# A change to a kernel

A Trainium2 kernel in raw Bass. Each change is traced through the code before it is run; then its result is given, and at the end why.

## The inputs

From the reference program:

~~~python
kernel_name = 'mk_audio_tower_d1_tok_aud1d512_r4_2ed2b3'
~~~

The reference program's inputs, by name, type and shape:

~~~text
x: float32 [64, 5000]
L0_tok_weight: float32 [16, 5000, 128]
L0_tok_bias: float32 [16, 128]
L0_tok_mask: float32 [5000, 128]
L0_attn_W_dq: float32 [128, 64]
L0_attn_W_uq: float32 [64, 128]
L0_attn_W_qr: float32 [64, 16]
L0_attn_W_dkv: float32 [128, 85]
L0_attn_W_ukv: float32 [85, 256]
L0_attn_W_kr: float32 [128, 16]
L0_attn_W_o: float32 [128, 128]
L0_attn_q_ln_g: float32 [64]
L0_attn_q_ln_b: float32 [64]
L0_attn_kv_ln_g: float32 [85]
L0_attn_kv_ln_b: float32 [85]
L0_ffn_gate_w: float32 [64, 128]
L0_ffn_w1: float32 [64, 128, 64]
L0_ffn_w3: float32 [64, 128, 64]
L0_ffn_w2: float32 [64, 64, 128]
L0_ffn_sw1: float32 [128, 128]
L0_ffn_sw3: float32 [128, 128]
L0_ffn_sw2: float32 [128, 128]
~~~

## The kernel

This version passes the check below. Parts that the changes do not touch are left out, as marked.

~~~python
import math
from contextlib import ExitStack
from itertools import islice
import numpy as np
import concourse.bass as bass
from concourse import mybir
ALU = mybir.AluOpType
ACT = mybir.ActivationFunctionType
AX = mybir.AxisListType
F32 = mybir.dt.float32
BF16 = mybir.dt.bfloat16
U32 = mybir.dt.uint32
I32 = mybir.dt.int32
P = 128
B, S, G, D = 64, 16, 5000, 128
NCH = 2 * B * (S // 2) // P
GC = G // P
GREM = G - GC * P
UC = GC // 3
UNITS = 6
RING = 2 * UNITS
NH, DH, R = 8, 16, 2
DK = DH + R
QP, KVP, RD = D // 2, 2 * D // 3, D // 8
E, H = 64, 64
SLOTS, SLOTS2 = 64, 32
NCH1 = 6
ROWS = (E * SLOTS, E * SLOTS2)
PAIRS = E // 2
PG = 4
GROUPS1, GROUPS = ROWS[0] // (PG * P), sum(ROWS) // (PG * P)
STEPS_B, STEPS_C = 2, 4
STORED_EARLY = 2
ROUTE_SCALE = 2.5
CAP = 256
LEAD = 3
HELD, SPLIT = 4, 6
POOL_SHARE = (2, 2, 2)
VECTOR_SHARE = (2, 1, 1, 1, 1)
QUARTERS = ((0, HELD), (HELD, SPLIT), (SPLIT, 10), (10, UC))
EPS = 1e-5
NEG = -3.0e38
SCALE = 1.0 / math.sqrt(DK)
FAR = 100000.0
C_ID, C_IOTA, C_COS, C_SIN, C_PAR, C_W = 0, 128, 192, 208, 224, 226
C_QKV = 2 * P
M_BEFORE, M_UPTO, M_SAME, M_W = 0, P, 2 * P, 3 * P
def EXPERTS(g):
    slots = SLOTS if g < GROUPS1 else SLOTS2
    count = PG * P // slots
    return (g if g < GROUPS1 else g - GROUPS1) * count, count, slots
def X_BANK(i):
    return (0, 1, 3, 4, 6)[i]
def T_BANK(g):
    return (0, 2)[g % 2]
def U_BANK(g):
    return (1, 5)[g % 2]
def M_BANK(g):
    return (3, 4)[g % 2]
def Y_BANK(g):
    return 7 if g < GROUPS1 else (7, 6)[g % 2]
def MASK_BANK(t):
    return (5, 7, 2)[t]
def MID_TILE(g):
    return g % 2 + (0 if g < STEPS_C else 4 if g < GROUPS1 else 2)
def shape_constants():
    c = np.zeros((P, C_W), np.float32)
    c[:, C_ID:C_ID + P] = np.eye(P)
    c[:, C_IOTA:C_IOTA + E] = np.arange(E)
    c[:, C_COS:C_COS + S] = np.cos(np.arange(S))
    c[:, C_SIN:C_SIN + S] = np.sin(np.arange(S))
    c[:, C_PAR:C_PAR + 2] = np.arange(P)[:, None] // SLOTS == np.arange(2)[None]
    return c
def order_masks():
    half, batch = np.arange(P) // B, np.arange(P) % B
    m = np.zeros((P, M_W), np.float32)
    m[:, M_BEFORE:M_BEFORE + P] = batch[:, None] < batch[None, :]
    m[:, M_UPTO:M_UPTO + P] = batch[:, None] <= batch[None, :]
    m[:, M_SAME:M_SAME + P] = batch[:, None] * 2 + half[:, None] < batch[None, :] * 2 + half[None, :]
    return m
def tower_kernel(nc, x, tok_w, tok_b, tok_mask, W_dq, W_uq, W_qr, W_dkv, W_ukv, W_kr, W_o,
                 q_ln_g, q_ln_b, kv_ln_g, kv_ln_b, gate_w, w1, w3, w2, sw1, sw3, sw2, consts, masks, out):
    with ExitStack() as ctx:
        def sb(name, shape, dt=F32):
            return ctx.enter_context(nc.sbuf_tensor(name, shape, dt))
        def sem(name):
            return ctx.enter_context(nc.semaphore(name))
        xs_dram, ys_dram = ([nc.dram_tensor(f"expert_{name}_{r + 1}", (ROWS[r], D), F32, kind="Internal").ap()
                             for r in range(2)] for name in ("inputs", "outputs"))
        bank = [ctx.enter_context(nc.psum_tensor(f"bank{i}", [P, 512], F32)) for i in range(8)]
        ring = sb("ring", [P, RING * UC * D])
        mask = sb("mask", [P, GC * D])
        w13 = sb("w13", [P, E, 2, H])
        w2p = sb("w2p", [P, PAIRS, D])
        xT = sb("xT", [P, GC * B])
        xrem = sb("xrem", [P, B])
# ... lines 97 to 106 left out
        wkr = sb("wkr", [P, S, R, NH])
        wqr = sb("wqr", [P, S, R, NH])
        half = sb("half", [P, 2])
        hres = sb("hres", [P, NCH, D])
        xf = sb("xf", [P, NCH, D])
        xfT = sb("xfT", [P, NCH * P])
        xnT = sb("xnT", [P, P])
        oT = sb("oT", [P, P])
        stats = sb("stats", [P, 4, 6])
        mv = sb("mv", [P, 4, 2])
        rstd = sb("rstd", [P, 4])
# ... lines 118 to 120 left out
        kcat = sb("kcat", [P, S, NH, DK])
        vcat = sb("vcat", [P, S, D])
        qcat = sb("qcat", [P, NH, DK])
        prod = sb("prod", [P, S * NH * DK])
# ... lines 125 to 128 left out
        topi = sb("topi", [P, NCH, 8], U32)
# ... lines 130 to 133 left out
        flag_i = sb("flag_i", [P, 1], I32)
        rank = sb("rank", [P, 2])
        slot = sb("slot", [P, NCH, 2])
        far = sb("far", [P, 2])
        s_idx = sb("scatter_index", [P, NCH, 2], U32)
        g_idx = sb("gather_index", [P, NCH, 2], U32)
        wrem = w2p[0:GREM + 1, 0:S, :]
        def ring_view(a, n):
            return ring[:, a:a + n]
# ... lines 143 to 157 left out
        xn = qkn[:, 0:D]
# ... lines 159 to 164 left out
        f_sil = ring_view(3072, 2 * H).rearrange("p (a h) -> p a h", h=H)
        f_mid = ring_view(3328, 2 * H)
        f_midT = ring_view(3584, P)
        raw, o_raw = bank[6][:, 0:S * NH], bank[6][:, P:P + D]
        ident = cst[:, C_ID:C_ID + P]
        iota = cst[:, C_IOTA:C_IOTA + E]
        s_x, s_cst, s_rem, s_mrem = sem("x_in"), sem("cst_in"), sem("rem_in"), sem("mrem_in")
        s_pw, s_qw, s_tw, s_sw = sem("proj_w_in"), sem("qkv_w_in"), sem("turned_w_in"), sem("shared_w_in")
# ... lines 173 to 178 left out
        s_xTp, s_xTs, s_wTp, s_wT, s_rope = (sem("x_transposed"), sem("xT_copied"), sem("w_transposed"),
                                             sem("wT_copied"), sem("rope_turned"))
        s_masked, s_pmask, s_remm, s_tok = sem("piece_masked"), sem("unit_masked_pool"), sem("rem_masked"), sem("third_summed")
        s_held = sem("mask_held")
        s_hres = sem("h_kept")
        s_var_h, s_var_qk, s_var_h2 = sem("variance_h"), sem("variance_qk"), sem("variance_h2")
        s_rstd_h, s_rstd_qk, s_rstd_h2 = sem("rstd_h"), sem("rstd_qk"), sem("rstd_h2")
        s_xn, s_xnT, s_xnTs, s_proj = sem("xn"), sem("xn_transposed"), sem("xnT_copied"), sem("projected")
        s_qkn, s_qkT, s_qkTs, s_qkv, s_kv = (sem("qk_normed"), sem("qk_transposed"), sem("qkT_copied"), sem("qkv"),
                                             sem("qkv_copied"))
        s_sc, s_p, s_o, s_oT, s_oTs, s_att = (sem("scores"), sem("probs"), sem("heads"), sem("o_transposed"),
                                              sem("oT_copied"), sem("attended"))
        s_xf, s_xfT, s_xfTs, s_gate = sem("xf"), sem("xf_transposed"), sem("xfT_copied"), sem("gate_logits")
        s_sel, s_rank, s_slot, s_scat = (sem("selected"), sem("ranked"), sem("slots"),
# ... lines 193 to 211 left out
        def both(j, t, a, b):
            r = (j % 2) * UNITS + 2 * t
            return ring[:, r * UC * D:(r + 2) * UC * D].rearrange("p (u f) -> p u f", u=2)[:, :, a * D:b * D]
        def unit(j, q, a=0, b=UC):
            r = (j % 2) * UNITS + q
            return ring[:, (r * UC + a) * D:(r * UC + b) * D]
# ... lines 218 to 256 left out
            def load_slots(r, i):
                t = 8 * i - (PG * GROUPS1 if r else 0)
                sp.dma_start(xs[:, 8 * i:8 * i + 8, :],
                             xs_dram[r][P * t:P * (t + 8), :].rearrange("(i p) d -> p i d", p=P)).then_inc(s_xs[i], 16)
            def store_group(g):
                r, t = (0, PG * g) if g < GROUPS1 else (1, PG * (g - GROUPS1))
                sp.wait_ge(s_ys, g + 1)
                sp.dma_start(ys_dram[r][P * t:P * (t + PG), :].rearrange("(i p) d -> p i d", p=P),
                             ys[:, PG * g:PG * g + PG, :]).then_inc(s_yout[r], 16)
# ... lines 266 to 277 left out
            def write_out():
                for i in range(NCH // 2):
                    sp.wait_ge(s_fin, 2 * i + 2)
                    for par in range(2):
                        sp.dma_start(out[:, 4 * i + par:4 * i + 4:2, :],
                                     fin[64 * par:64 * par + 64, 2 * i:2 * i + 2, :]).then_inc(s_out, 16)
# ... lines 284 to 294 left out
        def _(pool):
# ... lines 296 to 301 left out
            def root(s_var, n, a, b, s_rstd):
                pool.wait_ge(s_var, n)
                pool.tensor_tensor(rstd[:, a:b], mv[:, a:b, 1], half[:, 0:b - a], ALU.pow).then_inc(s_rstd, 1)
            pieces = iter([(j, q) for j in range(NCH) for q in range(UNITS)])
            def mask_pieces(n):
                for j, q in islice(pieces, n):
                    pool.wait_ge(s_ring[(j % 2) * UNITS + q], 16 * (j // 2 + 1))
                    if j == 0:
                        pool.wait_ge(s_mask[q // 2], 16)
                    m = (q // 2) * UC
                    pool.tensor_tensor(unit(j, q, SPLIT, UC), unit(j, q, SPLIT, UC), mask[:, (m + SPLIT) * D:(m + UC) * D],
                                       ALU.mult).then_inc(s_pmask, 1)
            def root_h(j):
                root(s_var_h, j + 1, 0, 1, s_rstd_h)
            def root_qk(j):
                root(s_var_qk, j + 1, 1, 3, s_rstd_qk)
            def root_h2(j):
                root(s_var_h2, j + 1, 3, 4, s_rstd_h2)
            def scatter(j):
                if j == 0:
                    pool.wait_ge(s_zero[0], 32)
                if j == NCH1:
                    pool.wait_ge(s_zero[1], 16)
                pool.wait_ge(s_slot, j + 1)
                for k in range(2):
                    pool.indirect_dma_start(
                        out=xs_dram[j // NCH1], out_offset=bass.IndirectOffsetOnAxis(ap=s_idx[:, j, k:k + 1], axis=0),
                        in_=xf[:, j, :], in_offset=None, bounds_check=ROWS[j // NCH1] - 1, oob_is_err=False).then_inc(s_scat[j // NCH1], 16)
# ... lines 330 to 342 left out
            def mid(g):
                pool.wait_ge(s_sil, g + 1)
                if g >= 2:
                    pool.wait_ge(s_t2, g - 1)
                pool.tensor_tensor(hm[g % 2].rearrange("p i (a h) -> p i a h", a=2),
                                   sil[g % 2].rearrange("p i (a h) -> p i a h", a=1).to_broadcast([P, PG, 2, H]),
                                   gt[g % 2].rearrange("p i (a h) -> p i a h", a=2), ALU.mult).then_inc(s_hm, 1)
# ... lines 350 to 374 left out
        def _(act):
            act.dma_start(cst[:], consts).then_inc(s_cst, 16)
            def hold_mask(t):
                act.wait_ge(s_mask[t], 16)
                act.copy(bank[MASK_BANK(t)][:], mask[:, t * UC * D:(t * UC + HELD) * D]).then_inc(s_held, 1)
            hold_mask(0)
            hold_mask(1)
            for i in range(5):
                act.wait_ge(s_xTp, i + 1)
                w = min(8, GC - 8 * i) * B
                act.copy(xT[:, 512 * i:512 * i + w], bank[X_BANK(i)][:, 0:w]).then_inc(s_xTs, 1)
            act.wait_ge(s_onesx, 1)
            act.copy(xrem[0:GREM, :], bank[X_BANK(4)][0:GREM, 448:512]).then_inc(s_xTs, 1)
            hold_mask(2)
            def keep_h(j):
                act.wait_ge(s_tok, 3 * j + 3)
                act.copy(hres[:, j, :], bank[j % 2][:, 0:D]).then_inc(s_hres, 1)
            def copy_xnT(j):
                act.wait_ge(s_xnT, j + 1)
                act.copy(xnT[:], bank[3][:, 0:P]).then_inc(s_xnTs, 1)
            def copy_qkv(j):
                act.wait_ge(s_qkT, j + 1)
                act.activation(cqT[0:QP, :], bank[3][0:QP, 0:P], ACT.Identity, bias=lnp[0:QP, 1:2], scale=lnp[0:QP, 0:1])
                act.activation(ckvT[0:KVP, :], bank[3][0:KVP, P:2 * P], ACT.Identity,
                               bias=lnp[0:KVP, 3:4], scale=lnp[0:KVP, 2:3]).then_inc(s_qkTs, 1)
                act.wait_ge(s_qkv, j + 1)
                act.copy(kcat[:, 2 * j:2 * j + 2, :, DH:DK].rearrange("p a h r -> p a r h"),
                         bank[3][:, C_QKV + D + RD:C_QKV + D + 3 * RD].rearrange("p (a r h) -> p a r h", a=2, r=R))
                act.copy(qcat[:, :, 0:DH], bank[3][:, C_QKV:C_QKV + D].rearrange("p (h d) -> p h d", d=DH))
                act.copy(qcat[:, :, DH:DK].rearrange("p h r -> p r h"),
                         bank[3][:, C_QKV + D:C_QKV + D + RD].rearrange("p (r h) -> p r h", r=R))
                act.copy(kcat[:, 2 * j:2 * j + 2, :, 0:DH],
                         bank[4][:].rearrange("p (a f) -> p a f", a=2)[:, :, 0:D].rearrange("p a (h d) -> p a h d", d=DH)
                         ).then_inc(s_kv, 1)
                act.copy(vcat[:, 2 * j:2 * j + 2, :],
                         bank[4][:].rearrange("p (a f) -> p a f", a=2)[:, :, D:2 * D]).then_inc(s_kv, 1)
            def probs(j):
                n = 2 * j + 2
                act.wait_ge(s_sc, j + 1)
                act.activation(raw[:, 0:n * NH], sc[:, 0:n * NH], ACT.Exp, scale=SCALE).then_inc(s_p, 1)
            def copy_oT(j):
                act.wait_ge(s_oT, j + 1)
                act.copy(oT[:], bank[6][:, 0:P]).then_inc(s_oTs, 1)
            def copy_xfT(j):
                act.wait_ge(s_xfT, j + 1)
                act.copy(xfT[:, P * j:P * j + P], bank[6][:, 256:384]).then_inc(s_xfTs, 1)
            for c in range(NCH):
# ... lines 422 to 424 left out
                if c == 1:
                    act.wait_ge(s_zsrc, 1)
                    for i in range(2):
                        act.dma_start(xs_dram[0].rearrange("(p r) d -> p (r d)", p=P)[:, 2048 * i:2048 * (i + 1)],
                                      prod[:, 0:2048]).then_inc(s_zero[0], 16)
                if c == 2:
                    act.wait_ge(s_wTp, 1)
                    act.copy(woT[:], bank[6][:, 0:D]).then_inc(s_wT, 1)
                    act.copy(gwT[:], bank[6][:, D:D + E]).then_inc(s_wT, 1)
                if d >= 0:
                    copy_oT(d)
                if b >= 0:
                    copy_xnT(b)
                if d >= 0:
                    copy_xfT(d)
                if b >= 0:
                    copy_qkv(b)
                if a >= 0:
                    keep_h(a)
                if b >= 0:
                    probs(b)
            def copy_xsT(g):
                act.wait_ge(s_t1, g + 1)
                if g >= 2:
                    act.wait_ge(s_m1, g - 1)
                act.copy(xsT[g % 2], bank[T_BANK(g)][:]).then_inc(s_xsT, 1)
            def silu(g):
                act.wait_ge(s_m1, g + 1)
                if g >= 2:
                    act.wait_ge(s_hm, g - 1)
                both = bank[U_BANK(g)][:].rearrange("p (i f) -> p i f", f=2 * H)
                if g < STEPS_C:
                    for par in range(2):
                        act.activation(gt[g % 2][:, :, H * par:H * par + H], both[:, :, H:2 * H], ACT.Identity,
                                       scale=cst[:, C_PAR + par:C_PAR + par + 1])
                act.activation(sil[g % 2], both[:, :, 0:H], ACT.Silu).then_inc(s_sil, 1)
            def copy_midT(g):
                act.wait_ge(s_t2, g + 1)
                if g >= 2:
                    act.wait_ge(s_m2, g - 1)
                act.copy(hT[g % 2], bank[M_BANK(g)][:]).then_inc(s_hT, 1)
            def copy_y(g):
                act.wait_ge(s_m2, g + 1)
                act.copy(ys[:, PG * g:PG * g + PG, :], bank[Y_BANK(g)][:].rearrange("p (i d) -> p i d", d=D)).then_inc(s_ys, 1)
            def expert_steps(first, last):
                for g in range(first, last):
                    if g == 0:
                        copy_xsT(0)
                        copy_xsT(1)
                    if g < GROUPS:
                        silu(g)
                    if 1 <= g <= GROUPS:
                        copy_midT(g - 1)
                    if g >= 2:
                        copy_y(g - 2)
                    if g + 2 < GROUPS1:
                        copy_xsT(g + 2)
            def silu_shared(i):
                act.wait_ge(s_sh1, i + 1)
                act.activation(ssil, bank[0][:], ACT.Silu).then_inc(s_ssil, 1)
            keep_h(NCH - 1)
            copy_oT(NCH - 3)
            copy_xnT(NCH - 2)
            copy_xfT(NCH - 3)
            copy_qkv(NCH - 2)
            copy_xnT(NCH - 1)
            probs(NCH - 2)
            silu_shared(0)
            copy_oT(NCH - 2)
            copy_qkv(NCH - 1)
            copy_xfT(NCH - 2)
            expert_steps(0, STEPS_B)
            probs(NCH - 1)
            expert_steps(STEPS_B, STEPS_C)
            copy_oT(NCH - 1)
            copy_xfT(NCH - 1)
            expert_steps(STEPS_C, GROUPS + 2)
            silu_shared(1)
            act.wait_ge(s_top, NCH)
            act.activation(ew[:, 0], top[:, :, 0:2], ACT.Exp, scale=-1.0).then_inc(s_exp, 1)
            act.wait_ge(s_flag, 1)
            full = act.value_load(flag_i[0:1, 0:1], min_val=0, max_val=1)
            with act.If(full == 1):
                with act.Fori(0, PAIRS) as i:
                    for j in range(NCH):
# ... lines 510 to 512 left out
                        act.wait_ge(s_ft, i * NCH + (j + 1))
                        act.copy(f_midT, bank[1][:, 0:P]).then_inc(s_fT, 1)
        @block.tensor
        def _(pe):
            pe.wait_ge(s_cst, 16)
            pe.wait_ge(s_x, 16)
            for c in range(GC):
                last = pe.transpose(bank[X_BANK(c // 8)][:, (c % 8) * B:(c % 8 + 1) * B], xst[:, c:GC * P:GC], ident[0:B, 0:B])
                if c % 8 == 7:
                    last.then_inc(s_xTp, 1)
            pe.transpose(bank[X_BANK(4)][0:GREM, 448:512], xst[:, GC * P:G], ident[0:B, 0:B]).then_inc(s_xTp, 1)
            pe.wait_ge(s_xTs, 6)
            def sum_genes(j, n):
                if j >= NCH:
                    return
                t, (a, b) = n // 4, QUARTERS[n % 4]
                if n % 4 < 2:
                    pe.wait_ge(s_masked, 6 * j + 2 * t + n % 4 + 1)
                elif n % 4 == 2:
                    pe.wait_ge(s_pmask, 6 * j + 2 * t + 2)
                if t == 0 and a == 0 and j >= 2:
                    pe.wait_ge(s_hres, j - 1)
                    pe.wait_ge(s_xn, j - 1)
                for c in range(a, b):
                    for par in range(2):
                        last = pe.matmul(bank[j % 2][64 * par:64 * par + 64, 0:D], xT[:, (UC * t + c) * B:(UC * t + c + 1) * B],
                                         unit(j, 2 * t + par, c, c + 1), start=(t == 0 and c == 0), stop=False)
                if n == 11:
                    if j == 0:
                        pe.wait_ge(s_remm, 1)
                        pe.wait_ge(s_rem, 32)
                    for par in range(2):
                        last = pe.matmul(bank[j % 2][64 * par:64 * par + 64, 0:D], xrem[0:GREM + 1, :],
                                         wrem[:, 2 * j + par, :], start=False, stop=True)
                if n % 4 == 3:
                    last.then_inc(s_tok, 1)
            def turn_xn(j):
                pe.wait_ge(s_xn, j + 1)
                if j >= 1:
                    pe.wait_ge(s_kv, 2 * j)
                pe.transpose(bank[3][:, 0:P], xn, ident).then_inc(s_xnT, 1)
            def project(j):
                pe.wait_ge(s_xnTs, j + 1)
                pe.matmul(bank[3][:, C_QKV:C_QKV + QP + KVP], xnT[:], wproj[:], start=True, stop=True).then_inc(s_proj, 1)
            def turn_qk(j):
                pe.wait_ge(s_qkn, j + 1)
                pe.transpose(bank[3][0:QP, 0:P], qkn[:, 0:QP], ident)
                pe.transpose(bank[3][0:KVP, P:2 * P], qkn[:, QP:], ident).then_inc(s_qkT, 1)
            def qkv(j):
                pe.wait_ge(s_qkTs, j + 1)
# ... lines 563 to 576 left out
            def turn_o(j):
                pe.wait_ge(s_o, j + 1)
                if j >= 1:
                    pe.wait_ge(s_slot, j)
                pe.transpose(bank[6][:, 0:P], o[:], ident).then_inc(s_oT, 1)
            def attend(j):
                pe.wait_ge(s_oTs, j + 1)
                pe.matmul(bank[6][:, P:P + D], oT[:], woT[:], start=True, stop=True).then_inc(s_att, 1)
            def turn_xf(j):
                pe.wait_ge(s_xf, j + 1)
                pe.transpose(bank[6][:, 256:384], xf[:, j, :], ident).then_inc(s_xfT, 1)
            def gate(j):
                pe.wait_ge(s_xfTs, j + 1)
                pe.matmul(bank[6][:, 384:384 + E], xfT[:, P * j:P * j + P], gwT[:], start=True, stop=True).then_inc(s_gate, 1)
            def rank_tokens(j):
                pe.wait_ge(s_sel, j + 1)
                pe.wait_ge(s_top, j + 1)
                first = 0 if j < NCH1 else NCH1
                last = pe.matmul(bank[6][:, 448:448 + E], ltri[:], msel[:, j], start=True, stop=(j == first))
                for i in range(first, j):
                    last = pe.matmul(bank[6][:, 448:448 + E], ones[:], msel[:, i], start=False, stop=(i == j - 1))
                last.then_inc(s_rank, 1)
# ... lines 599 to 634 left out
            def turn_xs(g):
                if g % 2 == 0:
                    pe.wait_ge(s_xs[g // 2], 16)
                if g >= 2:
                    pe.wait_ge(s_xsT, g - 1)
                for i in range(PG):
                    last = pe.transpose(bank[T_BANK(g)][:, i * P:(i + 1) * P], xs[:, PG * g + i, :], ident)
                last.then_inc(s_t1, 1)
# ... lines 643 to 656 left out
            def turn_mid(g):
                pe.wait_ge(s_hm, g + 1)
                if g >= 2:
                    pe.wait_ge(s_hT, g - 1)
                for i in range(PG):
                    last = pe.transpose(bank[M_BANK(g)][:, i * P:(i + 1) * P], hm[MID_TILE(g)][:, i, :], ident)
                last.then_inc(s_t2, 1)
# ... lines 664 to 678 left out
            def expert_steps(first, last):
                for g in range(first, last):
                    if g == 0:
                        turn_xs(0)
                        turn_xs(1)
                    if g < GROUPS:
                        up(g)
                    if 1 <= g <= GROUPS:
                        turn_mid(g - 1)
                    if g >= 2:
                        down(g - 2)
                    if g + 2 < GROUPS:
                        turn_xs(g + 2)
# ... lines 692 to 762 left out
        def _(dve):
            chain = [0]
            def mark(ins):
                chain[0] += 1
                ins.then_inc(s_dve, 1)
            def marked():
                dve.wait_ge(s_dve, chain[0])
            def then(ins):
                mark(ins)
                marked()
            dve.memset(ones[:], 1.0).then_inc(s_ones, 1)
            dve.memset(xrem[0:GREM + 1, :], 1.0).then_inc(s_onesx, 1)
            def turn_rope():
                dve.wait_ge(s_cst, 16)
                dve.wait_ge(s_pw, 64)
                for n, w, wr in ((P, wkr, 0), (QP, wqr, 1)):
                    win = rope_in[0:n, wr, :].rearrange("p (a h r) -> p a r h", a=1, r=R)
                    x1, x2 = (win[:, :, r, :].to_broadcast([n, S, NH]) for r in range(R))
                    cos, sin = (cst[0:n, c:c + S].rearrange("p (s a) -> p s a", a=1).to_broadcast([n, S, NH])
                                for c in (C_COS, C_SIN))
                    tmp = sc[0:n, 0:S * NH].rearrange("p (s h) -> p s h", h=NH)
                    tmp2 = prod[0:n, 2048:2048 + S * NH].rearrange("p (s h) -> p s h", h=NH)
                    if wr:
                        dve.wait_ge(s_rope, 1)
                    mark(dve.tensor_tensor(w[0:n, :, 0, :], x1, cos, ALU.mult))
                    mark(dve.tensor_tensor(tmp, x2, sin, ALU.mult))
                    mark(dve.tensor_tensor(w[0:n, :, 1, :], x2, cos, ALU.mult))
                    mark(dve.tensor_tensor(tmp2, x1, sin, ALU.mult))
                    marked()
                    dve.tensor_tensor(w[0:n, :, 0, :], w[0:n, :, 0, :], tmp, ALU.subtract)
                    dve.tensor_tensor(w[0:n, :, 1, :], w[0:n, :, 1, :], tmp2, ALU.add).then_inc(s_rope, 1)
            pieces = iter([(j, t, held) for j in range(NCH) for t in range(3) for held in (1, 0)])
            def mask_pieces(n):
                for j, t, held in islice(pieces, n):
                    a, b = (0, HELD) if held else (HELD, SPLIT)
                    if held:
                        for q in (2 * t, 2 * t + 1):
                            dve.wait_ge(s_ring[(j % 2) * UNITS + q], 16 * (j // 2 + 1))
                        if j == 0:
                            dve.wait_ge(s_held, t + 1)
                            dve.wait_ge(s_mask[t], 16)
                        m = bank[MASK_BANK(t)][:]
                    else:
                        m = mask[:, (t * UC + a) * D:(t * UC + b) * D]
                    dve.tensor_tensor(both(j, t, a, b), both(j, t, a, b),
                                      m.rearrange("p (u f) -> p u f", u=1).to_broadcast([P, 2, (b - a) * D]),
                                      ALU.mult).then_inc(s_masked, 1)
            def aggregate(a, b, s_var):
                for i in range(a, b):
                    mark(dve.bn_aggr(mv[:, i, :], stats[:, i, :]))
                marked()
                dve.tensor_scalar(mv[:, a:b, 1], mv[:, a:b, 1], EPS, None, ALU.add).then_inc(s_var, 1)
            def norm(out, v, i):
                return dve.tensor_scalar(out, v, mv[:, i, 0:1], rstd[:, i:i + 1], ALU.subtract, ALU.mult)
            def scores(j):
                n, f = 2 * j + 2, NH * DK
                dve.wait_ge(s_kv, 2 * j + 1)
                if j == 0:
                    dve.wait_ge(s_zero[0], 32)
                pr = prod[:, 0:n * f].rearrange("p (s f) -> p s f", f=f)
                then(dve.tensor_tensor(pr, kcat[:, 0:n].rearrange("p s h d -> p s (h d)"),
                                       qcat[:].rearrange("p (a h) d -> p a (h d)", a=1).to_broadcast([P, n, f]), ALU.mult))
                then(dve.tensor_reduce(raw[:, 0:n * NH], prod[:, 0:n * f].rearrange("p (s d) -> p s d", d=DK), AX.X, ALU.add))
                then(dve.memset(raw[0:64, (n - 1) * NH:n * NH], NEG))
            def less_max(j):
                n = 2 * j + 2
                sv = raw[:, 0:n * NH].rearrange("p (s h) -> p s h", h=NH)
                then(dve.tensor_reduce(mx[:, 0, :], sv.rearrange("p s h -> p h s"), AX.X, ALU.max))
                dve.tensor_tensor(sc[:, 0:n * NH].rearrange("p (s h) -> p s h", h=NH), sv,
                                  mx[:, 0:1, :].to_broadcast([P, n, NH]), ALU.subtract).then_inc(s_sc, 1)
            def heads(j):
                n = 2 * j + 2
                dve.wait_ge(s_p, j + 1)
                dve.wait_ge(s_kv, 2 * j + 2)
                pv = raw[:, 0:n * NH].rearrange("p (s h) -> p s h", h=NH)
                mark(dve.tensor_reduce(mx[:, 1, :], pv.rearrange("p s h -> p h s"), AX.X, ALU.add))
                pr = prod[:, 0:n * D].rearrange("p (f d) -> p f d", d=DH)
                then(dve.tensor_tensor(pr, vcat[:, 0:n, :].rearrange("p s (h d) -> p (s h) d", d=DH),
                                       raw[:, 0:n * NH].rearrange("p (f a) -> p f a", a=1).to_broadcast([P, n * NH, DH]), ALU.mult))
                mark(dve.reciprocal(mx[:, 2, :], mx[:, 1, :]))
                then(dve.tensor_reduce(o_raw, prod[:, 0:n * D].rearrange("p (s f) -> p f s", f=D), AX.X, ALU.add))
                dve.tensor_tensor(o[:].rearrange("p (h d) -> p h d", d=DH), o_raw.rearrange("p (h d) -> p h d", d=DH),
                                  mx[:, 2, :].rearrange("p (h a) -> p h a", a=1).to_broadcast([P, NH, DH]), ALU.mult).then_inc(s_o, 1)
            def stats_h(j):
                dve.wait_ge(s_hres, j + 1)
                then(dve.bn_stats(stats[:, 0, :], hres[:, j, :]))
                aggregate(0, 1, s_var_h)
            def norm_h(j):
                dve.wait_ge(s_rstd_h, j + 1)
                if j >= 1:
                    dve.wait_ge(s_qkT, j)
                norm(xn, bank[j % 2][:, 0:D], 0).then_inc(s_xn, 1)
            def stats_qk(j):
                dve.wait_ge(s_proj, j + 1)
                mark(dve.bn_stats(stats[:, 1, :], bank[3][:, C_QKV:C_QKV + QP]))
                mark(dve.bn_stats(stats[:, 2, :], bank[3][:, C_QKV + QP:C_QKV + QP + KVP]))
                marked()
                aggregate(1, 3, s_var_qk)
            def norm_qk(j):
                dve.wait_ge(s_rstd_qk, j + 1)
                norm(qkn[:, 0:QP], bank[3][:, C_QKV:C_QKV + QP], 1)
                norm(qkn[:, QP:], bank[3][:, C_QKV + QP:C_QKV + QP + KVP], 2).then_inc(s_qkn, 1)
            def add_attended(j):
                dve.wait_ge(s_att, j + 1)
                then(dve.tensor_tensor(hres[:, j, :], hres[:, j, :], bank[6][:, P:P + D], ALU.add))
                then(dve.bn_stats(stats[:, 3, :], hres[:, j, :]))
                aggregate(3, 4, s_var_h2)
            def norm_xf(j):
                dve.wait_ge(s_rstd_h2, j + 1)
                norm(xf[:, j, :], hres[:, j, :], 3).then_inc(s_xf, 1)
            def choose(j):
                dve.wait_ge(s_gate, j + 1)
                then(dve.max(top[:, j, :], bank[6][:, 384:384 + E]))
                dve.tensor_scalar(msel[:, j], bank[6][:, 384:384 + E], top[:, j, 1:2], None, ALU.is_ge).then_inc(s_sel, 1)
                dve.max_index(topi[:, j, :], top[:, j, :], bank[6][:, 384:384 + E]).then_inc(s_top, 1)
            def place(j):
                dve.wait_ge(s_rank, j + 1)
                dve.wait_ge(s_top, j + 1)
                for k in range(2):
                    mark(dve.scalar_tensor_tensor(rjunk[:, k], iota, topi[:, j, k:k + 1], bank[6][:, 448:448 + E],
                                                  ALU.is_equal, ALU.mult, accum_out=rank[:, k:k + 1]))
                marked()
                slots = float(SLOTS if j < NCH1 else SLOTS2)
                mark(dve.scalar_tensor_tensor(slot[:, j, :], topi[:, j, 0:2], slots, rank[:], ALU.mult, ALU.add))
                mark(dve.tensor_scalar(far[:], rank[:], slots, FAR, ALU.is_ge, ALU.mult))
                marked()
                dve.tensor_tensor(s_idx[:, j, :], slot[:, j, :], far[:], ALU.add).then_inc(s_slot, 1)
            def gather_slots(r, first, last):
                dve.tensor_scalar(g_idx[:, first:last], slot[:, first:last], float(ROWS[r] - 1), None, ALU.min).then_inc(s_gidx, 1)
            mask_pieces(LEAD)
            for c in range(NCH):
# ... lines 894 to 899 left out
                if c == 1:
                    turn_rope()
                mask_pieces(VECTOR_SHARE[1])
                if d >= 0:
                    norm_xf(d)
                if b >= 0:
                    norm_qk(b)
                mask_pieces(VECTOR_SHARE[2])
# ... lines 908 to 918 left out
                    stats_h(a)
                if b >= 0:
                    heads(b)
                if a >= 0:
                    norm_h(a)
                if c == 0:
                    dve.wait_ge(s_rem, 32)
                    dve.wait_ge(s_mrem, 16)
                    dve.tensor_tensor(wrem[0:GREM], wrem[0:GREM],
                                      mrem[0:GREM, :].rearrange("p (a n) -> p a n", a=1).to_broadcast([GREM, S, D]),
                                      ALU.mult).then_inc(s_remm, 1)
            def shared_mid(i):
                dve.wait_ge(s_ssil, i + 1)
                dve.tensor_tensor(shs, ssil, bank[1][:], ALU.mult).then_inc(s_shs, 1)
            def add_shared(i):
                dve.wait_ge(s_sh2, i + 1)
                hv = hres[:, 4 * i:4 * i + 4, :].rearrange("p j d -> p (j d)")
                dve.tensor_tensor(hv, hv, bank[5][:], ALU.add).then_inc(s_shared, 1)
            def copy_xsT(g):
                dve.wait_ge(s_t1, g + 1)
                dve.wait_ge(s_m1, g - 1)
                dve.tensor_copy(xsT[g % 2], bank[T_BANK(g)][:]).then_inc(s_xsT, 1)
            def mid(g):
                slots = EXPERTS(g)[2]
                dve.wait_ge(s_sil, g + 1)
                dve.wait_ge(s_t2, g - 1)
                for r in range(P // slots):
                    rows, half = slice(slots * r, slots * (r + 1)), r % 2 * H
                    last = dve.tensor_tensor(hm[MID_TILE(g)][rows, :, half:half + H], sil[g % 2][rows],
                                             bank[U_BANK(g)][rows].rearrange("p (i f) -> p i f", f=2 * H)[:, :, H:2 * H], ALU.mult)
                last.then_inc(s_hm, 1)
            j, k, l = NCH - 3, NCH - 2, NCH - 1
            add_attended(j)
            stats_qk(k)
            norm_xf(j)
            norm_qk(k)
            stats_h(l)
            choose(j)
            norm_h(l)
            place(j)
            gather_slots(0, 0, NCH1)
            scores(k)
# ... lines 961 to 963 left out
            heads(k)
            norm_qk(l)
            add_attended(k)
            norm_xf(k)
            choose(k)
            place(k)
            add_shared(0)
            scores(l)
            less_max(l)
            heads(l)
            add_attended(l)
            norm_xf(l)
            choose(l)
            place(l)
            gather_slots(1, NCH1, NCH)
# ... lines 979 to 988 left out
            def combine(j):
                dve.wait_ge(s_yg[j], 32)
                if j == 0:
                    dve.wait_ge(s_shared, 2)
                then(dve.scalar_tensor_tensor(fin[:, j, :], yg[:, 2 * j, :], wts[:, j, 0:1], hres[:, j, :], ALU.mult, ALU.add))
                dve.scalar_tensor_tensor(fin[:, j, :], yg[:, 2 * j + 1, :], wts[:, j, 1:2], fin[:, j, :],
                                         ALU.mult, ALU.add).then_inc(s_fin, 1)
# ... lines 996 to 1048 left out
_INS = ['x', 'L0_tok_weight', 'L0_tok_bias', 'L0_tok_mask', 'L0_attn_W_dq', 'L0_attn_W_uq', 'L0_attn_W_qr', 'L0_attn_W_dkv',
        'L0_attn_W_ukv', 'L0_attn_W_kr', 'L0_attn_W_o', 'L0_attn_q_ln_g', 'L0_attn_q_ln_b', 'L0_attn_kv_ln_g',
        'L0_attn_kv_ln_b', 'L0_ffn_gate_w', 'L0_ffn_w1', 'L0_ffn_w3', 'L0_ffn_w2', 'L0_ffn_sw1', 'L0_ffn_sw3', 'L0_ffn_sw2']
_OUTS = [((B, S, D), 'float32')]
def kernel(**inputs):
# ... lines 1054 to 1059 left out
    for name in _INS:
        a = _np.ascontiguousarray(inputs[name])
        arrays[f"in_{name}_dram"] = a
        args.append(nc.dram_tensor(f"in_{name}_dram", a.shape, _mybir.dt.from_np(a.dtype), kind="ExternalInput").ap())
    for name, c in (("consts_dram", shape_constants()), ("masks_dram", order_masks())):
        arrays[name] = c
        args.append(nc.dram_tensor(name, c.shape, _mybir.dt.from_np(c.dtype), kind="ExternalInput").ap())
    for i, (shape, dtype) in enumerate(_OUTS):
        dt = _mybir.dt.from_np(_np.dtype(dtype))
        args.append(nc.dram_tensor(f"out_{i}_dram", shape, dt, kind="ExternalOutput").ap())
# ... lines 1070 to 1074 left out
~~~

## The check

Each version is built for the chip and then run in the instruction-level simulator with its race detector on. The run must end, and the outputs must be finite and agree with the reference within bounds. A version can fail by a data race, a semaphore race, a deadlock, NaN or inf, wrong values, a read of memory that it has not written, or a refusal by the build. The simulator fills memory that was never written with NaN and refuses most reads of bytes that still belong to an earlier tile.

## Change 1, to the kernel above

~~~diff
--- before.py
+++ after.py
@@ -25,6 +25,7 @@
 E, H = 64, 64
 SLOTS, SLOTS2 = 64, 32
 NCH1 = 6
+DIRECT = NCH - 2
 ROWS = (E * SLOTS, E * SLOTS2)
 PAIRS = E // 2
 PG = 4
@@ -34,10 +35,9 @@
 ROUTE_SCALE = 2.5
 CAP = 256
 LEAD = 3
-HELD, SPLIT = 4, 6
+HELD = 4
 POOL_SHARE = (2, 2, 2)
 VECTOR_SHARE = (2, 1, 1, 1, 1)
-QUARTERS = ((0, HELD), (HELD, SPLIT), (SPLIT, 10), (10, UC))
 EPS = 1e-5
 NEG = -3.0e38
 SCALE = 1.0 / math.sqrt(DK)
@@ -50,7 +50,7 @@
     count = PG * P // slots
     return (g if g < GROUPS1 else g - GROUPS1) * count, count, slots
 def X_BANK(i):
-    return (0, 1, 3, 4, 6)[i]
+    return (0, 3, 4, 6, 0)[i]
 def T_BANK(g):
     return (0, 2)[g % 2]
 def U_BANK(g):
@@ -61,6 +61,11 @@
     return 7 if g < GROUPS1 else (7, 6)[g % 2]
 def MASK_BANK(t):
     return (5, 7, 2)[t]
+def SPLIT(t):
+    return HELD + (1, 1, 2)[t]
+def QUARTER(t, n):
+    edges = (0, HELD, SPLIT(t), 9, UC)
+    return edges[n], edges[n + 1]
 def MID_TILE(g):
     return g % 2 + (0 if g < STEPS_C else 4 if g < GROUPS1 else 2)
 def shape_constants():
@@ -107,6 +112,8 @@
         wkr = sb("wkr", [P, S, R, NH])
         wqr = sb("wqr", [P, S, R, NH])
         half = sb("half", [P, 2])
+        shift = sb("shift", [P, 2])
+        offset = sb("offset", [P, 2])
         hres = sb("hres", [P, NCH, D])
         xf = sb("xf", [P, NCH, D])
         xfT = sb("xfT", [P, NCH * P])
@@ -134,7 +141,6 @@
         flag_i = sb("flag_i", [P, 1], I32)
         rank = sb("rank", [P, 2])
         slot = sb("slot", [P, NCH, 2])
-        far = sb("far", [P, 2])
         s_idx = sb("scatter_index", [P, NCH, 2], U32)
         g_idx = sb("gather_index", [P, NCH, 2], U32)
         wrem = w2p[0:GREM + 1, 0:S, :]
@@ -165,7 +171,11 @@
         f_sil = ring_view(3072, 2 * H).rearrange("p (a h) -> p a h", h=H)
         f_mid = ring_view(3328, 2 * H)
         f_midT = ring_view(3584, P)
+        far = bank[6][:, 2 * P:2 * P + 2]
         raw, o_raw = bank[6][:, 0:S * NH], bank[6][:, P:P + D]
+        more = [bank[1][:, D * t:D * (t + SPLIT(t) - HELD)] for t in range(3)]
+        query = bank[3][:, C_QKV:C_QKV + D].rearrange("p (h d) -> p h d", d=DH)
+        query_rope = bank[3][:, C_QKV + D:C_QKV + D + RD].rearrange("p (r h) -> p h r", r=R)
         ident = cst[:, C_ID:C_ID + P]
         iota = cst[:, C_IOTA:C_IOTA + E]
         s_x, s_cst, s_rem, s_mrem = sem("x_in"), sem("cst_in"), sem("rem_in"), sem("mrem_in")
@@ -183,9 +193,11 @@
         s_hres = sem("h_kept")
         s_var_h, s_var_qk, s_var_h2 = sem("variance_h"), sem("variance_qk"), sem("variance_h2")
         s_rstd_h, s_rstd_qk, s_rstd_h2 = sem("rstd_h"), sem("rstd_qk"), sem("rstd_h2")
+        s_off = sem("norm_offset")
         s_xn, s_xnT, s_xnTs, s_proj = sem("xn"), sem("xn_transposed"), sem("xnT_copied"), sem("projected")
         s_qkn, s_qkT, s_qkTs, s_qkv, s_kv = (sem("qk_normed"), sem("qk_transposed"), sem("qkT_copied"), sem("qkv"),
                                              sem("qkv_copied"))
+        s_prod = sem("keys_times_query")
         s_sc, s_p, s_o, s_oT, s_oTs, s_att = (sem("scores"), sem("probs"), sem("heads"), sem("o_transposed"),
                                               sem("oT_copied"), sem("attended"))
         s_xf, s_xfT, s_xfTs, s_gate = sem("xf"), sem("xf_transposed"), sem("xfT_copied"), sem("gate_logits")
@@ -309,7 +321,7 @@
                     if j == 0:
                         pool.wait_ge(s_mask[q // 2], 16)
                     m = (q // 2) * UC
-                    pool.tensor_tensor(unit(j, q, SPLIT, UC), unit(j, q, SPLIT, UC), mask[:, (m + SPLIT) * D:(m + UC) * D],
+                    pool.tensor_tensor(unit(j, q, SPLIT(q // 2), UC), unit(j, q, SPLIT(q // 2), UC), mask[:, (m + SPLIT(q // 2)) * D:(m + UC) * D],
                                        ALU.mult).then_inc(s_pmask, 1)
             def root_h(j):
                 root(s_var_h, j + 1, 0, 1, s_rstd_h)
@@ -386,9 +398,26 @@
             act.wait_ge(s_onesx, 1)
             act.copy(xrem[0:GREM, :], bank[X_BANK(4)][0:GREM, 448:512]).then_inc(s_xTs, 1)
             hold_mask(2)
+            for t in range(3):
+                last = act.copy(more[t], mask[:, (t * UC + HELD) * D:(t * UC + SPLIT(t)) * D])
+            last.then_inc(s_held, 1)
             def keep_h(j):
                 act.wait_ge(s_tok, 3 * j + 3)
-                act.copy(hres[:, j, :], bank[j % 2][:, 0:D]).then_inc(s_hres, 1)
+                act.copy(hres[:, j, :], bank[0][:, 0:D]).then_inc(s_hres, 1)
+            offsets = [0]
+            def norm(out, v, i):
+                act.mul(offset[:, i:i + 1], shift[:, i:i + 1], rstd[:, 3 * i:3 * i + 1]).then_inc(s_off, 1)
+                offsets[0] += 1
+                act.wait_ge(s_off, offsets[0])
+                return act.activation(out, v, ACT.Identity, bias=offset[:, i:i + 1], scale=rstd[:, 3 * i:3 * i + 1])
+            def norm_h(j):
+                act.wait_ge(s_rstd_h, j + 1)
+                if j >= 1:
+                    act.wait_ge(s_qkT, j)
+                norm(xn, hres[:, j, :], 0).then_inc(s_xn, 1)
+            def norm_xf(j):
+                act.wait_ge(s_rstd_h2, j + 1)
+                norm(xf[:, j, :], hres[:, j, :], 1).then_inc(s_xf, 1)
             def copy_xnT(j):
                 act.wait_ge(s_xnT, j + 1)
                 act.copy(xnT[:], bank[3][:, 0:P]).then_inc(s_xnTs, 1)
@@ -400,9 +429,9 @@
                 act.wait_ge(s_qkv, j + 1)
                 act.copy(kcat[:, 2 * j:2 * j + 2, :, DH:DK].rearrange("p a h r -> p a r h"),
                          bank[3][:, C_QKV + D + RD:C_QKV + D + 3 * RD].rearrange("p (a r h) -> p a r h", a=2, r=R))
-                act.copy(qcat[:, :, 0:DH], bank[3][:, C_QKV:C_QKV + D].rearrange("p (h d) -> p h d", d=DH))
-                act.copy(qcat[:, :, DH:DK].rearrange("p h r -> p r h"),
-                         bank[3][:, C_QKV + D:C_QKV + D + RD].rearrange("p (r h) -> p r h", r=R))
+                if j >= DIRECT:
+                    act.copy(qcat[:, :, 0:DH], query)
+                    act.copy(qcat[:, :, DH:DK], query_rope)
                 act.copy(kcat[:, 2 * j:2 * j + 2, :, 0:DH],
                          bank[4][:].rearrange("p (a f) -> p a f", a=2)[:, :, 0:D].rearrange("p a (h d) -> p a h d", d=DH)
                          ).then_inc(s_kv, 1)
@@ -431,18 +460,20 @@
                     act.wait_ge(s_wTp, 1)
                     act.copy(woT[:], bank[6][:, 0:D]).then_inc(s_wT, 1)
                     act.copy(gwT[:], bank[6][:, D:D + E]).then_inc(s_wT, 1)
+                if a >= 0:
+                    keep_h(a)
                 if d >= 0:
                     copy_oT(d)
                 if b >= 0:
                     copy_xnT(b)
                 if d >= 0:
+                    norm_xf(d)
                     copy_xfT(d)
                 if b >= 0:
                     copy_qkv(b)
+                    probs(b)
                 if a >= 0:
-                    keep_h(a)
-                if b >= 0:
-                    probs(b)
+                    norm_h(a)
             def copy_xsT(g):
                 act.wait_ge(s_t1, g + 1)
                 if g >= 2:
@@ -485,18 +516,22 @@
             keep_h(NCH - 1)
             copy_oT(NCH - 3)
             copy_xnT(NCH - 2)
+            norm_xf(NCH - 3)
             copy_xfT(NCH - 3)
             copy_qkv(NCH - 2)
+            norm_h(NCH - 1)
             copy_xnT(NCH - 1)
             probs(NCH - 2)
             silu_shared(0)
             copy_oT(NCH - 2)
             copy_qkv(NCH - 1)
+            norm_xf(NCH - 2)
             copy_xfT(NCH - 2)
             expert_steps(0, STEPS_B)
             probs(NCH - 1)
             expert_steps(STEPS_B, STEPS_C)
             copy_oT(NCH - 1)
+            norm_xf(NCH - 1)
             copy_xfT(NCH - 1)
             expert_steps(STEPS_C, GROUPS + 2)
             silu_shared(1)
@@ -517,6 +552,8 @@
             pe.wait_ge(s_cst, 16)
             pe.wait_ge(s_x, 16)
             for c in range(GC):
+                if c == 32:
+                    pe.wait_ge(s_xTs, 1)
                 last = pe.transpose(bank[X_BANK(c // 8)][:, (c % 8) * B:(c % 8 + 1) * B], xst[:, c:GC * P:GC], ident[0:B, 0:B])
                 if c % 8 == 7:
                     last.then_inc(s_xTp, 1)
@@ -525,24 +562,23 @@
             def sum_genes(j, n):
                 if j >= NCH:
                     return
-                t, (a, b) = n // 4, QUARTERS[n % 4]
+                t, (a, b) = n // 4, QUARTER(n // 4, n % 4)
                 if n % 4 < 2:
                     pe.wait_ge(s_masked, 6 * j + 2 * t + n % 4 + 1)
                 elif n % 4 == 2:
                     pe.wait_ge(s_pmask, 6 * j + 2 * t + 2)
-                if t == 0 and a == 0 and j >= 2:
-                    pe.wait_ge(s_hres, j - 1)
-                    pe.wait_ge(s_xn, j - 1)
+                if n == 0 and j >= 1:
+                    pe.wait_ge(s_hres, j)
                 for c in range(a, b):
                     for par in range(2):
-                        last = pe.matmul(bank[j % 2][64 * par:64 * par + 64, 0:D], xT[:, (UC * t + c) * B:(UC * t + c + 1) * B],
+                        last = pe.matmul(bank[0][64 * par:64 * par + 64, 0:D], xT[:, (UC * t + c) * B:(UC * t + c + 1) * B],
                                          unit(j, 2 * t + par, c, c + 1), start=(t == 0 and c == 0), stop=False)
                 if n == 11:
                     if j == 0:
                         pe.wait_ge(s_remm, 1)
                         pe.wait_ge(s_rem, 32)
                     for par in range(2):
-                        last = pe.matmul(bank[j % 2][64 * par:64 * par + 64, 0:D], xrem[0:GREM + 1, :],
+                        last = pe.matmul(bank[0][64 * par:64 * par + 64, 0:D], xrem[0:GREM + 1, :],
                                          wrem[:, 2 * j + par, :], start=False, stop=True)
                 if n % 4 == 3:
                     last.then_inc(s_tok, 1)
@@ -550,6 +586,8 @@
                 pe.wait_ge(s_xn, j + 1)
                 if j >= 1:
                     pe.wait_ge(s_kv, 2 * j)
+                if 1 <= j <= DIRECT:
+                    pe.wait_ge(s_prod, j)
                 pe.transpose(bank[3][:, 0:P], xn, ident).then_inc(s_xnT, 1)
             def project(j):
                 pe.wait_ge(s_xnTs, j + 1)
@@ -794,7 +832,7 @@
             pieces = iter([(j, t, held) for j in range(NCH) for t in range(3) for held in (1, 0)])
             def mask_pieces(n):
                 for j, t, held in islice(pieces, n):
-                    a, b = (0, HELD) if held else (HELD, SPLIT)
+                    a, b = (0, HELD) if held else (HELD, SPLIT(t))
                     if held:
                         for q in (2 * t, 2 * t + 1):
                             dve.wait_ge(s_ring[(j % 2) * UNITS + q], 16 * (j // 2 + 1))
@@ -802,8 +840,11 @@
                             dve.wait_ge(s_held, t + 1)
                             dve.wait_ge(s_mask[t], 16)
                         m = bank[MASK_BANK(t)][:]
+                    elif j == 0:
+                        m = mask[:, (t * UC + a) * D:(t * UC + b) * D]
                     else:
-                        m = mask[:, (t * UC + a) * D:(t * UC + b) * D]
+                        dve.wait_ge(s_held, 4)
+                        m = more[t]
                     dve.tensor_tensor(both(j, t, a, b), both(j, t, a, b),
                                       m.rearrange("p (u f) -> p u f", u=1).to_broadcast([P, 2, (b - a) * D]),
                                       ALU.mult).then_inc(s_masked, 1)
@@ -811,17 +852,27 @@
                 for i in range(a, b):
                     mark(dve.bn_aggr(mv[:, i, :], stats[:, i, :]))
                 marked()
+                if i in (0, 3):
+                    dve.tensor_scalar(shift[:, i // 3:i // 3 + 1], mv[:, i, 0:1], -1.0, None, ALU.mult)
                 dve.tensor_scalar(mv[:, a:b, 1], mv[:, a:b, 1], EPS, None, ALU.add).then_inc(s_var, 1)
             def norm(out, v, i):
                 return dve.tensor_scalar(out, v, mv[:, i, 0:1], rstd[:, i:i + 1], ALU.subtract, ALU.mult)
+            def over_keys(q, n):
+                return q.rearrange("p (a h) d -> p a h d", a=1).to_broadcast([P, n, NH, q.shape[2]])
             def scores(j):
                 n, f = 2 * j + 2, NH * DK
                 dve.wait_ge(s_kv, 2 * j + 1)
                 if j == 0:
                     dve.wait_ge(s_zero[0], 32)
-                pr = prod[:, 0:n * f].rearrange("p (s f) -> p s f", f=f)
-                then(dve.tensor_tensor(pr, kcat[:, 0:n].rearrange("p s h d -> p s (h d)"),
-                                       qcat[:].rearrange("p (a h) d -> p a (h d)", a=1).to_broadcast([P, n, f]), ALU.mult))
+                keys, pr = kcat[:, 0:n], prod[:, 0:n * f].rearrange("p (s h d) -> p s h d", h=NH, d=DK)
+                if j < DIRECT:
+                    main, turned = query, query_rope
+                else:
+                    main, turned = qcat[:, :, 0:DH], qcat[:, :, DH:DK]
+                mark(dve.tensor_tensor(pr[:, :, :, 0:DH], keys[:, :, :, 0:DH], over_keys(main, n), ALU.mult))
+                dve.tensor_tensor(pr[:, :, :, DH:DK], keys[:, :, :, DH:DK], over_keys(turned, n), ALU.mult).then_inc(s_prod, 1)
+                dve.wait_ge(s_prod, j + 1)
+                marked()
                 then(dve.tensor_reduce(raw[:, 0:n * NH], prod[:, 0:n * f].rearrange("p (s d) -> p s d", d=DK), AX.X, ALU.add))
                 then(dve.memset(raw[0:64, (n - 1) * NH:n * NH], NEG))
             def less_max(j):
@@ -847,11 +898,6 @@
                 dve.wait_ge(s_hres, j + 1)
                 then(dve.bn_stats(stats[:, 0, :], hres[:, j, :]))
                 aggregate(0, 1, s_var_h)
-            def norm_h(j):
-                dve.wait_ge(s_rstd_h, j + 1)
-                if j >= 1:
-                    dve.wait_ge(s_qkT, j)
-                norm(xn, bank[j % 2][:, 0:D], 0).then_inc(s_xn, 1)
             def stats_qk(j):
                 dve.wait_ge(s_proj, j + 1)
                 mark(dve.bn_stats(stats[:, 1, :], bank[3][:, C_QKV:C_QKV + QP]))
@@ -867,9 +913,6 @@
                 then(dve.tensor_tensor(hres[:, j, :], hres[:, j, :], bank[6][:, P:P + D], ALU.add))
                 then(dve.bn_stats(stats[:, 3, :], hres[:, j, :]))
                 aggregate(3, 4, s_var_h2)
-            def norm_xf(j):
-                dve.wait_ge(s_rstd_h2, j + 1)
-                norm(xf[:, j, :], hres[:, j, :], 3).then_inc(s_xf, 1)
             def choose(j):
                 dve.wait_ge(s_gate, j + 1)
                 then(dve.max(top[:, j, :], bank[6][:, 384:384 + E]))
@@ -883,10 +926,11 @@
                                                   ALU.is_equal, ALU.mult, accum_out=rank[:, k:k + 1]))
                 marked()
                 slots = float(SLOTS if j < NCH1 else SLOTS2)
-                mark(dve.scalar_tensor_tensor(slot[:, j, :], topi[:, j, 0:2], slots, rank[:], ALU.mult, ALU.add))
-                mark(dve.tensor_scalar(far[:], rank[:], slots, FAR, ALU.is_ge, ALU.mult))
+                for k in range(2):
+                    mark(dve.tensor_scalar(slot[:, j, k:k + 1], topi[:, j, k:k + 1], slots, rank[:, k:k + 1], ALU.mult, ALU.add))
+                mark(dve.tensor_scalar(far, rank[:], slots, FAR, ALU.is_ge, ALU.mult))
                 marked()
-                dve.tensor_tensor(s_idx[:, j, :], slot[:, j, :], far[:], ALU.add).then_inc(s_slot, 1)
+                dve.tensor_tensor(s_idx[:, j, :], slot[:, j, :], far, ALU.add).then_inc(s_slot, 1)
             def gather_slots(r, first, last):
                 dve.tensor_scalar(g_idx[:, first:last], slot[:, first:last], float(ROWS[r] - 1), None, ALU.min).then_inc(s_gidx, 1)
             mask_pieces(LEAD)
@@ -900,8 +944,6 @@
                 if c == 1:
                     turn_rope()
                 mask_pieces(VECTOR_SHARE[1])
-                if d >= 0:
-                    norm_xf(d)
                 if b >= 0:
                     norm_qk(b)
                 mask_pieces(VECTOR_SHARE[2])
@@ -919,8 +961,6 @@
                     stats_h(a)
                 if b >= 0:
                     heads(b)
-                if a >= 0:
-                    norm_h(a)
                 if c == 0:
                     dve.wait_ge(s_rem, 32)
                     dve.wait_ge(s_mrem, 16)
@@ -950,11 +990,9 @@
             j, k, l = NCH - 3, NCH - 2, NCH - 1
             add_attended(j)
             stats_qk(k)
-            norm_xf(j)
             norm_qk(k)
             stats_h(l)
             choose(j)
-            norm_h(l)
             place(j)
             gather_slots(0, 0, NCH1)
             scores(k)
@@ -964,7 +1002,6 @@
             heads(k)
             norm_qk(l)
             add_attended(k)
-            norm_xf(k)
             choose(k)
             place(k)
             add_shared(0)
@@ -972,7 +1009,6 @@
             less_max(l)
             heads(l)
             add_attended(l)
-            norm_xf(l)
             choose(l)
             place(l)
             gather_slots(1, NCH1, NCH)
~~~

### Trace

1. Hunks in order.
 - Constants: `DIRECT = 6` (NCH is 8), `HELD = 4`, `SPLIT(t)` = 5, 5, 6, and `QUARTER` edges (0,4,SPLIT,9,13).
 - `X_BANK` becomes (0,3,4,6,0).
 - SBUF `shift` and `offset`, [P,2] each, are added; `far` moves to bank 6 columns 256:258.
 - `more` views lie in bank 1; `query` and `query_rope` views lie in bank 3. Semaphores `s_off` and `s_prod` are new.
 - The Pool mask range uses `SPLIT(q // 2)`.
 - ACT fills `more`, runs `norm_h` and `norm_xf`, reads bank 0 in `keep_h`, copies qcat only for j>=6, and has a new order.
 - PE waits at c==32, sums every chunk in bank 0, and `turn_xn` waits `s_prod`.
 - DVE masks from `more`, writes `shift`, splits the product in `scores`, changes `place`, and loses both norms.

2. Input transposes. Chunks 0..7 go to bank 0 and chunks 32..38 plus the remainder go there again. Could PE overwrite bank 0 before ACT copies it? `if c == 32: pe.wait_ge(s_xTs, 1)` waits for the first copy. `s_xTp` gets increments at c=7,15,23,31 and at the remainder, 5 in all; the fifth copy waits 5 with w = 7*64 = 448, and the remainder sits in 448:512. Genes start after `s_xTs` 6, so bank 0 is drained.

3. Mask in bank 1. The views are 0:128, 128:256 and 256:512, exactly 512 fp32. ACT writes them after three `hold_mask` calls, hence after all `s_mask`; the fourth `s_held` increment follows the last copy. DVE piece (0,t,0) reads SBUF; piece (1,0,0) waits `s_held` 4. Can that wait stall? ACT needs only masks, transposes and `s_onesx`, which DVE sets at its start. The operation takes one PSUM and one SBUF tensor, so the second-PSUM-input trap in the Trainium skill's PSUM page does not apply.

4. End of bank 1's life. Shared and `U_BANK(0)` write bank 1 later. The last mask read is piece 48; `sum_genes(7,9)` waits 6*7+2*2+1+1 = 48. PE work issued after that sum is ordered behind the reads. Shared's own lines are left out; its bank 0 result is consumed by ACT after `keep_h(7)`, its bank 1 result by DVE in `shared_mid`.

5. Quarters. t=0: 0..4, 4..5, 5..9, 9..13; t=2: 4..6, 6..9. DVE masks below SPLIT and Pool masks SPLIT..13, and the PE waits follow the same edges. Every chunk is covered once.

6. One sum bank. `sum_genes(j,0)` waits `s_hres` j, so `keep_h(j-1)` has read bank 0 before `start` clears it. The dropped `s_xn` wait protected the DVE norm's PSUM read; the norm now reads `hres`. For j=7 the old odd bank is replaced by bank 0; `turn_xn(7)` waits `s_xn` 8, which follows `keep_h(7)` on ACT.

7. Does the tighter wait form a cycle? Take sum j=c+1. The earlier code waited `s_xn` c, raised by `norm_h(c-1)` after `heads(c-2)` on DVE. Therefore all PE work that DVE iteration c needs up to that point stood before the sum in PE order. ACT's iteration c needs the same chain, then `keep_h(c)` needs `s_tok` 3c+3 from earlier PE work. For j=1 the new wait needs `keep_h(0)` at ACT c=1, behind `s_zsrc`, whose producer is left out. For j=2, `keep_h(1)` stands behind `act.wait_ge(s_wTp, 1)`; the PE call position is left out, so that residual stays open.

8. `shift`. After `marked()`, i is 0, 2 or 3; calls (0,1) and (3,4) write columns 0 and 1. The next DVE instruction raises `s_var`, Pool raises `s_rstd`, ACT then reads. The DVE queue is strict FIFO by the Trainium skill's PSUM page. Could `stats_h(j+1)` overwrite column 0 early? It waits `keep_h(j+1)`, behind `norm_h(j)` on ACT. Column 1 is rewritten in `add_attended(j+1)`, behind `copy_oT(j+1)`, which follows `norm_xf(j)` both in the loop and in the tail.

9. `offset`. ACT's read after its own write is covered by `act.wait_ge(s_off, offsets[0])`, counting 1 to 16 with ACT the sole incrementer. The result x*rstd - mean*rstd equals the earlier norm. Indices 3*i pick rstd 0 and 3. `act.mul` takes a per-partition operand here; the Trainium skill's ScalarE page lets scale be a [128,1] pointer.

10. `xn` and `hres`. `norm_h(j)` waits `s_qkT` j before replacing qkn. `norm_qk(j)` comes after `s_proj`, hence after `turn_xn(j)`. `add_attended(j)` rewrites `hres[j]` only after attention j, which depends on that norm. `xf` passes through `s_xf`, gate and `s_slot` before the scatter.

11. `scores`. For j=0..5 DVE reads bank 3 after `s_kv` 2j+1, which follows ACT's bank-3 rope copy; the later vcat copy reads bank 4. PE's next write is `turn_xn(j+1)`, waiting `s_prod` j+1 for j+1=1..6. Last direct trip: j=5 gives `s_prod` 6, awaited by `turn_xn(6)`. For 6 and 7 qcat is used; `copy_qkv(7)` follows `probs(6)`, so it cannot overwrite qcat under `scores(6)`. That also keeps expert bank 3 (`M_BANK(0)`) clear of `scores(7)`.

12. Shapes. query broadcast is [P,n,8,16]; query_rope has steps 0,1,8 over [n,8,2]. Three free dims are also used by the printed Pool `mid`. Columns 0:16 and 16:18 fill every prod element. `dve.wait_ge(s_prod, j + 1)` and `marked()` cover both products before the reduction.

13. `far` in bank 6. Is another engine there during `place(j)`? `copy_xfT(j)` preceded gate and rank; the next `turn_o(j+1)` waits `s_slot` j+1, raised after far is read. In the printed tail, `scores` and hence `probs` come after `place`; the loop's call is left out. The write is fp32, and the final add has one PSUM input. Slot per k computes topi*slots + rank, as before, with fp32 scalars.

14. ACT's new order. Loop: `keep_h(a)`, `copy_oT(d)`, `copy_xnT(b)`, `norm_xf(d)`, `copy_xfT(d)`, `copy_qkv(b)`, `probs(b)`, `norm_h(a)`; each input depends on earlier ACT work or on DVE work earlier in its sequence. Tail: `norm_xf(6)` follows `copy_qkv(7)`, matching DVE's `norm_qk(l)` then `add_attended(k)`. It would hang only if PE issued `turn_xf(6)` before `qkv(7)`; those calls are left out.

15. Weighing: no printed line shows a fault. The riskiest new access is DVE reading `query` from bank 3, closed by `pe.wait_ge(s_prod, j)` in `turn_xn`. What remains is a possible hang through unseen PE order, in the `s_wTp` or tail positions. The forecast is a pass.

Verdict before the run: it passes the check (chance of passing: 77 in 100).

### Result

The version passed the check. It also gave the right result on a Trainium2 chip.

## Why change 1 passed

A near version failed with a data race:

~~~text
PsumBankConflict: PSUM bank conflict (core 0): Activation WRITE(bank1) and the earlier DVE READ(bank1) both use PSUM bank 1, partitions 0-31, and nothing orders them: the earlier instruction is DVE instruction #4 and engine Activation is only synchronized with DVE instructions through #0.
Prior Instruction I-2513 : DVE TensorTensor out=[dt.float32@ring_set+512:[[19968, 128], [1664, 2], [1, 128]]] in=[dt.float32@ring_set+512:[[19968, 128], [1664, 2], [1, 128]], dt.float32@bank1_set:[[512, 128], [0, 2], [1, 128]]] op=AluOpType.mult  update:S[piece_masked]++1
[cut]
~~~

From that version to this one (the hunks that bear on the fault; 14 others are left out):

~~~diff
--- before.py
+++ after.py
@@ -387,5 +389,4 @@
             def hold_mask(t):
                 act.wait_ge(s_mask[t], 16)
-                act.copy(more[t], mask[:, (t * UC + HELD) * D:(t * UC + SPLIT(t)) * D])
                 act.copy(bank[MASK_BANK(t)][:], mask[:, t * UC * D:(t * UC + HELD) * D]).then_inc(s_held, 1)
             hold_mask(0)
@@ -398,7 +399,24 @@
             act.copy(xrem[0:GREM, :], bank[X_BANK(4)][0:GREM, 448:512]).then_inc(s_xTs, 1)
             hold_mask(2)
+            for t in range(3):
+                last = act.copy(more[t], mask[:, (t * UC + HELD) * D:(t * UC + SPLIT(t)) * D])
+            last.then_inc(s_held, 1)
             def keep_h(j):
                 act.wait_ge(s_tok, 3 * j + 3)
                 act.copy(hres[:, j, :], bank[0][:, 0:D]).then_inc(s_hres, 1)
+            offsets = [0]
+            def norm(out, v, i):
+                act.mul(offset[:, i:i + 1], shift[:, i:i + 1], rstd[:, 3 * i:3 * i + 1]).then_inc(s_off, 1)
+                offsets[0] += 1
+                act.wait_ge(s_off, offsets[0])
+                return act.activation(out, v, ACT.Identity, bias=offset[:, i:i + 1], scale=rstd[:, 3 * i:3 * i + 1])
+            def norm_h(j):
+                act.wait_ge(s_rstd_h, j + 1)
+                if j >= 1:
+                    act.wait_ge(s_qkT, j)
+                norm(xn, hres[:, j, :], 0).then_inc(s_xn, 1)
+            def norm_xf(j):
+                act.wait_ge(s_rstd_h2, j + 1)
+                norm(xf[:, j, :], hres[:, j, :], 1).then_inc(s_xf, 1)
             def copy_xnT(j):
                 act.wait_ge(s_xnT, j + 1)
@@ -817,5 +841,8 @@
                             dve.wait_ge(s_mask[t], 16)
                         m = bank[MASK_BANK(t)][:]
+                    elif j == 0:
+                        m = mask[:, (t * UC + a) * D:(t * UC + b) * D]
                     else:
+                        dve.wait_ge(s_held, 4)
                         m = more[t]
                     dve.tensor_tensor(both(j, t, a, b), both(j, t, a, b),
~~~

The easiest place to break is bank 1, where all three `more` views lie: ACT writes them and DVE reads them while masking. A skill-page rule decides it: two engines may not touch one PSUM bank and 32-partition quadrant at once, disjoint columns included.

In the passing version `elif j == 0` takes the mask from SBUF. From j = 1, `dve.wait_ge(s_held, 4)` comes before the first `m = more[t]`. Three increments come from `hold_mask`; the fourth sits on the last of the three copies into bank 1, so every ACT write there precedes every DVE mask read.

The near version copied `more[t]` inside `hold_mask(t)` and read it already at j = 0. The message's DVE read has output `ring_set+512`, which is HELD*D = 4*128, with two rows 1664 apart and 128 wide: piece (0, 0, 0) reading `more[0]`. That read was ordered after the first `hold_mask`, but nothing held ACT's later copies into bank 1 until it ended. The message does not print the ACT instruction; it is likely the copy of `more[1]` or `more[2]`. "nothing orders them" is the same gap. The near version on the chip: not run.

The trace in hindsight. The forecast was right. Step 3 decided it: "piece (0,t,0) reads SBUF; piece (1,0,0) waits `s_held` 4", with the fourth increment after the last copy. That is exactly what the near version lacked, although step 15 named the `query` read of bank 3 as the riskiest access.

Recounted: views 0:128, 128:256 and 256:512; piece 48; 16 `s_off` increments; `s_prod` 6 at the last direct trip.

Steps 4, 7, 13 and 14 rested partly on left-out lines: the shared steps, the `s_zsrc` and `s_wTp` positions, the loop's `place` call and PE's tail order. The pass settles the open doubts about a hang in steps 7 and 14.

To carry over. When a change parks several constants in one PSUM bank, check that each write to any part of the bank is ordered, one way or the other, against each read of any part in the same 32-partition quadrant by another engine; a wait for the part being read is not enough.
